# A change to a kernel

A Trainium2 kernel in raw Bass. Each change is traced through the code before it is run; then its result is given, and at the end why.

## The inputs

From the reference program:

~~~python
kernel_name = 'mk_seq_postln_d1_jaxref_r4_b1f5cf'
_drawn_inputs = setup_inputs
def setup_inputs(seed: int=0):
    np.random.seed(seed)
    _w = jnp.asarray
    def _L0_attn_setup():
        import jax, jax.numpy as jnp
        import numpy as np
        B, SQ, HIDDEN = (2, 512, 512)
        HEADS, GROUPS, KVC = (16, 4, 128)
        HPG = HEADS // GROUPS
        LAYER_INDEX = 1
        SCALE = KVC ** (-0.5)
        key = jax.random.key(seed)
        k1, k2, k3, k4 = jax.random.split(key, 4)
        return {'x': jax.random.normal(k1, (B, SQ, HIDDEN), jnp.float32), 'w_q': jax.random.normal(k2, (HIDDEN, HEADS * KVC), jnp.float32) * 0.02, 'w_kv': jax.random.normal(k3, (HIDDEN, 2 * GROUPS * KVC), jnp.float32) * 0.02, 'w_dense': jax.random.normal(k4, (HEADS * KVC, HIDDEN), jnp.float32) * 0.02}
    _L0_attn_in = _L0_attn_setup()
    def _L0_ffn_setup():
        import jax, jax.numpy as jnp
        import numpy as np
        D_MODEL = 512
        D_EXPERT = 2048
        EPS = 1e-08
        def ternary_quant(w):
            scale = jnp.mean(jnp.abs(w)) + EPS
            q = jnp.clip(jnp.round(w / scale), -1.0, 1.0) * scale
            return w + jax.lax.stop_gradient(q - w)
        key = jax.random.key(seed)
        k_x, k_up, k_gate, k_down = jax.random.split(key, 4)
        std_in = 1.0 / np.sqrt(D_MODEL)
        std_exp = 1.0 / np.sqrt(D_EXPERT)
        return {'x': jax.random.normal(k_x, (4, 512, D_MODEL), dtype=jnp.float32), 'W_up': jax.random.normal(k_up, (D_EXPERT, D_MODEL), dtype=jnp.float32) * std_in, 'W_gate': jax.random.normal(k_gate, (D_EXPERT, D_MODEL), dtype=jnp.float32) * std_in, 'W_down': jax.random.normal(k_down, (D_MODEL, D_EXPERT), dtype=jnp.float32) * std_exp}
    _L0_ffn_in = _L0_ffn_setup()
    _d = {'L0_attn_x': _L0_attn_in['x'], 'L0_attn_w_q': _L0_attn_in['w_q'], 'L0_attn_w_kv': _L0_attn_in['w_kv'], 'L0_attn_w_dense': _L0_attn_in['w_dense'], 'L0_ffn_W_up': _L0_ffn_in['W_up'], 'L0_ffn_W_gate': _L0_ffn_in['W_gate'], 'L0_ffn_W_down': _L0_ffn_in['W_down']}
    _x0 = _d['L0_attn_x']
    _d['L0_attn_x'] = jax.random.normal(jax.random.fold_in(jax.random.key(seed), 1), (4, 512, 512), dtype=_x0.dtype)
    del _x0
    return _d
def setup_inputs(seed=0):
    import zlib
    import numpy as np
    out = dict(_drawn_inputs(seed))
    spreads = {}
    factors = {'L0_attn_w_q': 6.013}
    for name, (base, spread) in spreads.items():
        noise = np.random.default_rng([zlib.crc32(name.encode()), seed]).standard_normal(out[name].shape)
        drawn = base * np.exp(spread * noise) if base else spread * noise
        out[name] = jnp.asarray(drawn.astype(out[name].dtype))
    for name, factor in factors.items():
        out[name] = (out[name] * factor).astype(out[name].dtype)
    return out
~~~

## The kernel

This version passes the check below. Parts that the changes do not touch are left out, as marked.

~~~python
from contextlib import ExitStack
import concourse.bass as bass
from concourse import mybir
F32 = mybir.dt.float32
F32R = mybir.dt.float32r
ALU = mybir.AluOpType
ACT = mybir.ActivationFunctionType
P = 128
B = 4
S = 512
D = 512
KT = D // P
G = 4
HPG = 4
DH = 128
E = 2048
C = 4
ET = E // C // P
QT = S // P
N = B * HPG
# ... lines 21 to 28 left out
PT_AT = {0: 0, 1: 512, 3: 896, 2: 1024}
PT_CHUNKS = (((0,), 0, 512), ((1, 3), 512, 512), ((2,), 1024, 256))
RAW = 5
FRAW = 4
def layer(nc, x, x_t, w_q, w_k, w_v, w_dense, w_up, w_gate, w_down, out):
    with ExitStack() as ctx:
# ... lines 35 to 38 left out
        xt_hi = sb("xt_hi", [P, KT, B * S], F32R)
        xt_lo = sb("xt_lo", [P, KT, B * S], F32R)
        resid = sb("resid", [P, B * QT, D])
        wa_hi = sb("wa_hi", [P, HPG, KT * P], F32R)
        wa_lo = sb("wa_lo", [P, HPG, KT * P], F32R)
        wd_hi = sb("wd_hi", [P, HPG, D], F32R)
# ... lines 45 to 49 left out
        raw = sb("raw", [P, RAW, 512])
        fraw = sb("fraw", [P, FRAW, 512])
# ... lines 52 to 55 left out
        vt = sb("vt", [P, S])
# ... lines 57 to 61 left out
        mid_hi = sb("mid_hi", [P, 2, HPG, S], F32R)
        mid_lo = sb("mid_lo", [P, 2, HPG, S], F32R)
        mask = sb("mask", [P, S], mybir.dt.bfloat16)
        ident = sb("ident", [P, P])
# ... lines 66 to 73 left out
        scales = sb("scales", [P, 4])
        thr = sb("thr", [P, 4])
        nthr = sb("nthr", [P, 4])
# ... lines 77 to 79 left out
        rstd = sb("rstd", [P, QT])
        power = sb("power", [P, QT])
# ... lines 82 to 92 stand in the diff
        fraw_landed = [sem(f"fraw_landed{i}") for i in range(FRAW)]
        resid_loaded = sem("resid_loaded")
# ... lines 95 to 109 left out
        v_ready = sem("v_ready")
        scores_ready = sem("scores_ready")
# ... lines 112 to 125 left out
        masked = sem("masked")
# ... lines 127 to 130 left out
        out_added = sem("out_added")
        abs_added = sem("abs_added")
        tot_done = sem("tot_done")
        step = sem("step")
# ... lines 135 to 143 left out
        x1t_ready = sem("x1t_ready")
        x1t_hi = sem("x1t_hi")
        x1t_split = sem("x1t_split")
        below_done = sem("below_done")
        tern_done = sem("tern_done")
        up_ready = sem("up_ready")
        gate_ready = sem("gate_ready")
        down_ready = sem("down_ready")
        silu_done = sem("silu_done")
        hid_done = sem("hid_done")
        hid_hi = sem("hid_hi")
        hid_split = sem("hid_split")
# ... lines 156 to 178 left out
        def parts(piece):
            kind, i, j = piece
            at = slice(i * S, (i + 1) * S)
# ... lines 182 to 188 left out
        def source(piece, g):
            kind, ahead_by, j = piece
            if kind == "x":
# ... lines 192 to 197 stand in the diff
        def _(sp):
            def release(piece):
# ... lines 200 to 251 left out
        def _(pool):
# ... lines 253 to 262 left out
            def wait_apart():
                pool.sem_inc(pool_passed, 1)
# ... lines 265 to 292 left out
            with pool.Fori(0, G) as g:
                for n in range(N):
# ... lines 295 to 299 left out
                    if n in when:
                        with pool.If(g < G - 1):
                            for m in when[n]:
                                kind, _, j = ahead[m]
# ... lines 304 to 310 left out
            def one_over_std(at, tiles, before):
                pool.wait_ge(stats_done, tiles)
# ... lines 313 to 320 stand in the diff
        def _(act):
            copy = nc.scalar.copy
            for s in (pt_hi_done, ctx_hi, abs_done):
                act.sem_inc(s, START)
            for m, piece in enumerate(on_vector):
                s = slot_of["first", piece]
                act.wait_ge(raw_landed[s], landed_at["first", piece])
                copy(parts(piece)[0], raw[:, s, :]).then_inc(first_hi, 1)
# ... lines 329 to 332 left out
            def pt_evacuate(head, chunk):
                _, at, w = PT_CHUNKS[chunk]
# ... lines 335 to 339 left out
            def next_q(g, n):
                act.wait_ge(q_ready, g * N + n + 2)
                copy(qt_hi[:], ps[:, Q_BANK, :]).then_inc(q_hi, 1)
            def next_k(g, b):
                act.wait_ge(k_ready, g * B + b + 2)
                copy(kt_hi[:], ps[:, OUT_BANK, :]).then_inc(k_hi, 1)
            def load_ffn(at, n):
                which, et = divmod(n, ET)
                act.dma_start(fraw[:, n % FRAW, :], (w_up, w_gate, w_down)[which][at, et]).then_inc(
# ... lines 349 to 364 stand in the diff
                    else:
                        with act.If(g > 0):
                            pt_evacuate(g * N + n, 0)
                            pt_evacuate(g * N + n, 1)
                    if n:
                        pt_evacuate(g * N + n, 2)
# ... lines 371 to 380 stand in the diff
                        nc.scalar.activation(t, t, ACT.Exp, bias=negmax[:, n % 2, i:i + 1], scale=SCALE,
                                             accum_out=rowsum[:, n % 2, i:i + 1]).then_inc(exp_done, 1)
                    if n < N - 1:
                        next_q(g, n)
# ... lines 385 to 390 stand in the diff
                        else:
                            with act.If(g < G - 1):
                                next_k(g, b)
                    if h == 0:
                        act.wait_ge(vt_ready, g * B + b + 1)
                        copy(vt[:], ps[:, OUT_BANK, :]).then_inc(vt_copied, 1)
# ... lines 397 to 404 left out
                    if n < 3 * ET:
                        which, et = divmod(n, ET)
                        s = n % FRAW
                        act.wait_ge(fraw_landed[s], g * 16 * (3 * ET // FRAW) + 16 * (n // FRAW + 1))
                        act.wait_ge(abs_added, START + g)
                        nc.scalar.activation(fraw[:, s, :], fraw[:, s, :], ACT.Abs,
                                             accum_out=abs_part[:, which, et:et + 1]).then_inc(abs_done, 1)
                        if n + FRAW - 1 < 3 * ET:
                            act.wait_ge(abs_done, START + g * 3 * ET + n)
                            load_ffn(g, n + FRAW - 1)
                        else:
# ... lines 416 to 435 stand in the diff
            hidden_high(0, 1)
# ... lines 437 to 448 stand in the diff
                    if b:
                        silu(c, u)
                        hidden_high(c, u)
                    else:
                        with act.If(c > 0):
                            silu(c, u)
# ... lines 455 to 462 stand in the diff
                dve.sem_inc(s, START)
            links = [0]
            def link(ins):
                links[0] += 1
                ins.then_inc(step, 1)
                dve.wait_ge(step, links[0])
            def low(lo, src, hi):
                return nc.vector.tensor_tensor(lo, src, hi.bitcast(F32), ALU.subtract)
# ... lines 471 to 479 left out
            def pt_low(head, chunk):
                _, at, w = PT_CHUNKS[chunk]
                dve.wait_ge(pt_hi_done, START + head * 3 - 2 + chunk)
                low(pt_lo[:, at:at + w], ps[:, PT_BANKS[chunk], 0:w], pt_hi[:, at:at + w]).then_inc(pt_split, 1)
            def ctx_low(head, b, h):
                dve.wait_ge(ctx_hi, START + head)
                low(mid_lo[:, b % 2, h, :], ps[:, CTX_BANK, :], mid_hi[:, b % 2, h, :]).then_inc(ctx_split, 1)
            def next_q(g, n):
                dve.wait_ge(q_hi, g * N + n + 2)
                low(qt_lo[:], ps[:, Q_BANK, :], qt_hi[:]).then_inc(q_split, 1)
# ... lines 490 to 507 stand in the diff
                for t in range(QT):
                    aggregate(t, (batches + 1) * QT)
            def normalise(b, t):
                r = resid[:, b * QT + t, :]
                nc.vector.tensor_scalar(r, r, mv[:, t, 0:1], rstd[:, t:t + 1], ALU.subtract,
                                        ALU.mult).then_inc(ln_done, 1)
            def batch_normalise(b, batches):
# ... lines 515 to 541 stand in the diff
                link(nc.vector.tensor_scalar(thr[:, 0:3], scales[:, 0:3], 0.5, None, ALU.mult))
                link(nc.vector.tensor_scalar(nthr[:, 0:3], scales[:, 0:3], -0.5, None, ALU.mult))
                link(nc.vector.tensor_tensor(scales[:, 3:4], scales[:, 1:2], scales[:, 2:3], ALU.mult))
            def early_ffn(n):
                if n in (7, 11):
                    batch_stats((n - 7) // 4, (n - 7) // 4)
                if n in (8, 12):
                    batch_normalise((n - 8) // 4, (n - 8) // 4)
                if n == 12:
                    dve.wait_ge(abs_added, START + G)
# ... lines 552 to 571 stand in the diff
                    else:
# ... lines 573 to 575 left out
                    for a, i in enumerate(TILE_ORDER):
# ... lines 577 to 580 left out
                        nc.vector.tensor_tensor_reduce(
                            out=probs[:, n % 2, S_SBUF[i]:S_SBUF[i] + w], in0=flat[:, S_PSUM[i]:S_PSUM[i] + w],
                            in1=mask[:, S - w:S], scale=1.0, scalar=NEG, op0=ALU.add, op1=ALU.max,
                            accum_out=rowmax[:, n % 2, i:i + 1]).then_inc(masked, 1)
                    dve.wait_ge(masked, START + (g * N + n) * 4 + 4)
                    nc.vector.tensor_scalar(negmax[:, n % 2, :], rowmax[:, n % 2, :], -SCALE, None,
                                            ALU.mult).then_inc(negmax_done, 1)
                    if n:
                        pt_low(g * N + n, 2)
# ... lines 590 to 595 stand in the diff
                            add_out(g * N + (b - 1) * QT + tiles[0] + 1, b - 1, tiles[0])
                        else:
                            with dve.If(g > 0):
                                add_out(g * N - QT + tiles[0] + 1, B - 1, tiles[0])
# ... lines 600 to 614 left out
                    for i in TILE_ORDER:
                        t = probs[:, n % 2, S_SBUF[i]:S_SBUF[i] + P * (i + 1)]
                        nc.vector.tensor_scalar(t, t, rinv[:, n % 2, i:i + 1], None, ALU.mult).then_inc(normed, 1)
                    if tiles:
                        if b:
                            add_out(g * N + (b - 1) * QT + tiles[1] + 1, b - 1, tiles[1])
# ... lines 621 to 629 stand in the diff
                        else:
# ... lines 631 to 637 left out
                    if h == 0:
                        dve.wait_ge(v_hi_done, g * B + b + 1)
                        low(v_lo[:], ps[:, OUT_BANK, :], v_hi[:]).then_inc(v_split, 1)
            def add_down(tiles, b, t, bank):
                dve.wait_ge(down_ready, START + tiles)
# ... lines 643 to 689 stand in the diff
                                dve.wait_ge(down_added, START + c * N + b * QT)
                                batch_stats(b - 1, B + b - 1)
# ... lines 692 to 726 stand in the diff
                if t < QT:
                    add_down(C * N - QT + t + 1, B - 1, t, DOWN_BANKS[t])
                    dve.wait_ge(down_added, START + C * N - QT + t + 1)
                    take_stats(B - 1, t)
# ... lines 731 to 737 left out
        def _(pe):
            mm = nc.tensor.matmul
            for s in (pt_ready, out_ready, down_ready, ctx_ready):
                pe.sem_inc(s, START)
            def product(bank_ap, terms):
                for n, (w, v) in enumerate(terms):
                    last = mm(bank_ap, w, v, start=n == 0, stop=n == len(terms) - 1)
                return last
            def project(bank, w_hi, w_lo, b):
                at = slice(b * S, (b + 1) * S)
# ... lines 748 to 758 left out
            def transpose_chunk(par, chunk):
                js, _, _ = PT_CHUNKS[chunk]
                at = 0
                for j in js:
                    for i in range(j, QT):
                        last = nc.tensor.transpose(ps[:, PT_BANKS[chunk], at:at + P],
# ... lines 765 to 767 left out
            def transposes_ab(heads, par):
                pe.wait_ge(normed, START + heads * 4 + 4)
                pe.wait_ge(pt_split, START + heads * 3)
                transpose_chunk(par, 0)
                transpose_chunk(par, 1)
# ... lines 773 to 775 left out
            def pv(heads, batches):
# ... lines 777 to 780 left out
                for j in (0, 1, 3, 2):
                    w = S - j * P
                    at = PT_AT[j]
                    for v, p in ((v_hi, pt_hi), (v_hi, pt_lo), (v_lo, pt_hi)):
                        last = mm(ps[:, CTX_BANK, j * P:S], v[:, j * P:(j + 1) * P], p[:, at:at + w],
# ... lines 786 to 795 stand in the diff
                        (mid_lo[:, par, h, at], wd_hi[:, h, :]))]).then_inc(out_ready, 1)
            need = {p: n + 1 for n, p in enumerate(on_vector)}
            for k in range(KT):
                pe.wait_ge(first_split, need["x", 0, k])
                at = slice(k * P, (k + 1) * P)
                for n, (w, v) in enumerate(((wk_hi, xt_hi), (wk_hi, xt_lo), (wk_lo, xt_hi))):
                    last = mm(ps[:, OUT_BANK, :], w[:, at], v[:, k, 0:S], start=k + n == 0,
                              stop=k == KT - 1 and n == 2)
            last.then_inc(k_ready, 1)
            pe.wait_ge(first_split, need["q", 0, 0])
# ... lines 806 to 828 stand in the diff
                        with pe.If(g > 0):
                            transposes_ab(g * N + n - 1, (n - 1) % 2)
                    pe.wait_ge(q_split, g * N + n + 1)
                    if h == 0:
                        pe.wait_ge(k_split, g * B + b + 1)
                    pe.wait_ge(masked, START + (g * N + n) * 4)
                    for i in TILE_ORDER:
                        at, w = slice(i * P, (i + 1) * P), P * (i + 1)
                        last = product(flat[:, S_PSUM[i]:S_PSUM[i] + w], [
                            (qt_hi[:, at], kt_hi[:, 0:w]), (qt_hi[:, at], kt_lo[:, 0:w]), (qt_lo[:, at], kt_hi[:, 0:w])])
                        if i:
                            last.then_inc(scores_ready, 1)
                    if n:
                        transposes_c(g * N + n - 1, (n - 1) % 2)
# ... lines 843 to 853 stand in the diff
                            if first:
# ... lines 855 to 875 left out
                        next_q()
# ... lines 877 to 882 stand in the diff
                        if b < B - 1:
                            pe.wait_ge(out_added, START + g * N + b * QT)
                            k_project(b + 1)
                        else:
                            with pe.If(g < G - 1):
                                pe.wait_ge(out_added, START + g * N + b * QT)
# ... lines 889 to 901 left out
                    if h == 0:
                        pe.wait_ge(vt_copied, g * B + b + 1)
# ... lines 904 to 956 stand in the diff
                    for v in (mid_hi, mid_lo):
                        last = mm(ps[:, DOWN_BANKS[t % 2] if bank is None else bank, :], v[:, par, et, at], wd_hi[:, et, :],
                                  start=et == 0 and v is mid_hi, stop=et == ET - 1 and v is mid_lo)
                return last
            def down_tile(tiles, par, t):
                pe.wait_ge(down_added, START + tiles - (t if t < 2 else 1))
                down(par, t).then_inc(down_ready, 1)
            with pe.Fori(0, C) as c:
                for u in range(N):
# ... lines 966 to 977 stand in the diff
                                if b == 1:
                                    pe.wait_ge(tern_done, (c + 1) * 3 * ET)
                                    pe.wait_ge(out_added, START + G * N)
# ... lines 981 to 983 left out
                    else:
                        with pe.If(c > 0):
# ... lines 986 to 994 stand in the diff
            for t in (0, 1):
                down(par, t, (0, 1, 2), DOWN_BANKS[t])
            pe.wait_ge(hid_split, START + C * N)
            for t in range(QT):
                down(par, t, (3,) if t < 2 else range(ET), DOWN_BANKS[t]).then_inc(down_ready, 1)
# ... lines 1000 to 1025 left out
~~~

## The check

Each version is built for the chip and then run in the instruction-level simulator with its race detector on. The run must end, and the outputs must be finite and agree with the reference within bounds. A version can fail by a data race, a semaphore race, a deadlock, NaN or inf, wrong values, a read of memory that it has not written, or a refusal by the build. The simulator fills memory that was never written with NaN and refuses most reads of bytes that still belong to an earlier tile.

## Change 1, to the kernel above

~~~diff
--- before.py
+++ after.py
@@ -82,11 +82,25 @@
         ps = ctx.enter_context(nc.psum_tensor("ps", [P, 8, 512], F32))
         flat = ps[:, :, :].rearrange("p a b -> p (a b)")
         PT_BANKS, Q_BANK, CTX_BANK, OUT_BANK = (3, 4, 3), 5, 6, 7
-        UP_BANKS, GATE_BANKS, DOWN_BANKS, LN_BANKS = (0, 1), (2, 5), (6, 7, 3, 4), (3, 4)
-        X1_BANKS = (OUT_BANK, Q_BANK)
+        UP_BANKS, GATE_BANKS, DOWN_BANKS, X1_BANKS = (7, 0), (5, 2), (6, 1, 3, 4), (3, 4)
         TOT = ps[:, 1, 384:387]
+        x1_pieces = ([(b, k, t, 2, ps[:, 1, 256:512]) for b, ks in ((0, range(KT)), (1, (0, 1)))
+                      for k in ks for t in (0, 2)]
+                     + [(b, k, 0, QT, ps[:, X1_BANKS[k % 2], :]) for b in (1, 2, 3) for k in range(KT)
+                        if (b, k) >= (1, 2)])
+        N_HALF = sum(p[3] == 2 for p in x1_pieces)
+        early_x1 = {(9, 0): 0, (9, 1): 1, (9, 2): 2, (10, 0): 3, (10, 1): 4, (10, 2): 5, (11, 0): 6, (12, 0): 7,
+                    (14, 0): 8, (14, 1): 9, (14, 2): 10, (15, 0): 11}
+        def x1_pieces_of(b, ks=range(KT)):
+            return [m for m, p in enumerate(x1_pieces) if p[0] == b and p[1] in ks and m >= N_HALF]
+        def x1_count(b, k):
+            return max(m for m, p in enumerate(x1_pieces) if p[:2] == (b, k)) + 1
+        def x1_tokens(m):
+            b, _, t, n, _ = x1_pieces[m]
+            return slice(b * S + t * P, b * S + (t + n) * P)
         sil = probs[:, 0, 0:1024].rearrange("p (a s) -> p a s", a=2)
-        hid = [raw[:, 0, :], raw[:, 1, :]]
+        hid = [raw[:, n, :] for n in (0, 1)]
+        below = [raw[:, n, :] for n in (2, 3, 4)]
         x_nat = x.rearrange("b (t p) d -> b p t d", p=P)
         out_nat = out.rearrange("b (t p) d -> b p t d", p=P)
         raw_landed = [sem(f"raw_landed{i}") for i in range(RAW)]
@@ -192,6 +206,8 @@
                 return x_t[ahead_by, j]
             at = after(g, G) if ahead_by else g
             return {"k": w_k, "v": w_v}[kind][at] if kind in "kv" else {"q": w_q, "d": w_dense}[kind][at, j]
+        LANDED0 = 16 * (G * 3 * ET // FRAW)
+        PER_C = 16 * (3 * ET // FRAW)
         START = 5
         block = ctx.enter_context(nc.Block())
         @block.sync
@@ -313,8 +329,34 @@
                 nc.gpsimd.tensor_scalar(std[:, at], mv[:, at, 1], LN_EPS, None, ALU.add).then_inc(std_done, 1)
                 pool.wait_ge(std_done, before + 1)
                 nc.gpsimd.tensor_tensor(rstd[:, at], std[:, at], power[:, at], ALU.pow).then_inc(rstd_done, 1)
-            for batches in range(2 * B - 1):
+            def batch_one_over_std(batches):
                 one_over_std(slice(0, QT), (batches + 1) * QT, batches)
+            def compare_below(which, base, m, pieces):
+                pool.wait_ge(fraw_landed[m % FRAW], base + LANDED0 + 16 * (m // FRAW + 1))
+                if m >= len(below):
+                    pool.wait_ge(tern_done, pieces - len(below) + 1)
+                wait_apart()
+                nc.gpsimd.tensor_scalar(below[m % len(below)], fraw[:, m % FRAW, :], nthr[:, which:which + 1], None,
+                                        ALU.is_lt).then_inc(below_done, 1)
+            batch_one_over_std(0)
+            batch_one_over_std(1)
+            pool.wait_ge(step, 4)
+            for m in range(6):
+                compare_below(m % 2, 0, m, m)
+            batch_one_over_std(2)
+            for m in (6, 7):
+                compare_below(m % 2, 0, m, m)
+            with pool.Fori(0, C) as c:
+                for m in range(2 * ET, 3 * ET):
+                    compare_below(2, c * PER_C, m, c * 3 * ET + m)
+                with pool.If(c < 1):
+                    batch_one_over_std(3)
+                with pool.If(c < C - 1):
+                    for m in range(3 * ET, 5 * ET):
+                        compare_below(m % 2, c * PER_C, m, c * 3 * ET + m)
+                with pool.If(c > C - 2):
+                    for batches in range(B, 2 * B - 1):
+                        batch_one_over_std(batches)
             for t in range(QT):
                 one_over_std(slice(t, t + 1), (2 * B - 1) * QT + t + 1, 2 * B - 1 + t)
         @block.scalar
@@ -349,16 +391,28 @@
                     fraw_landed[n % FRAW], 16)
             for n in range(FRAW - 1):
                 load_ffn(0, n)
-            def x1_high(b, k, bank):
-                act.wait_ge(x1t_ready, b * KT + k + 1)
-                copy(xt_hi[:, k, b * S:(b + 1) * S], ps[:, bank, :]).then_inc(x1t_hi, 1)
+            def x1_high(m):
+                act.wait_ge(x1t_ready, m + 1)
+                copy(xt_hi[:, x1_pieces[m][1], x1_tokens(m)], x1_pieces[m][4]).then_inc(x1t_hi, 1)
+            def early(g, n, place):
+                if (n, place) in early_x1:
+                    with act.If(g > G - 2):
+                        x1_high(early_x1[n, place])
+            def silu(c, u):
+                act.wait_ge(up_ready, c * N + u + 1)
+                if u >= 2:
+                    act.wait_ge(hid_done, START + c * N + u - 1)
+                nc.scalar.activation(sil[:, u % 2, :], ps[:, UP_BANKS[u % 2], :], ACT.Silu,
+                                     scale=scales[:, 0:1]).then_inc(silu_done, 1)
+            def hidden_high(c, u):
+                b, et = divmod(u, ET)
+                act.wait_ge(hid_done, START + c * N + u + 1)
+                copy(mid_hi[:, b % 2, et, :], hid[u % 2]).then_inc(hid_hi, 1)
             with act.Fori(0, G) as g:
                 for n in range(N):
                     b, h = divmod(n, HPG)
                     before = (b, h - 1) if h else ((b - 1) % B, HPG - 1)
-                    if n == N - 1:
-                        with act.If(g > G - 2):
-                            x1_high(0, 0, X1_BANKS[0])
+                    early(g, n, 0)
                     if n:
                         pt_evacuate(g * N + n, 0)
                         pt_evacuate(g * N + n, 1)
@@ -371,10 +425,7 @@
                     else:
                         with act.If(g > 0):
                             pt_evacuate(g * N + n, 2)
-                    if n == N - 1:
-                        with act.If(g > G - 2):
-                            x1_high(0, 1, X1_BANKS[1])
-                            x1_high(0, 2, X1_BANKS[0])
+                    early(g, n, 1)
                     act.wait_ge(negmax_done, g * N + n + 1)
                     for i in TILE_ORDER:
                         t = probs[:, n % 2, S_SBUF[i]:S_SBUF[i] + P * (i + 1)]
@@ -385,6 +436,9 @@
                     else:
                         with act.If(g < G - 1):
                             next_q(g, n)
+                        with act.If(g > G - 2):
+                            silu(0, 0)
+                    early(g, n, 2)
                     if h == 3:
                         if b < B - 1:
                             next_k(g, b)
@@ -416,20 +470,8 @@
                             with act.If(g < G - 1):
                                 act.wait_ge(abs_done, START + g * 3 * ET + n)
                                 load_ffn(after(g, G), n + FRAW - 1 - 3 * ET)
-            def silu(c, u):
-                act.wait_ge(up_ready, c * N + u + 1)
-                if u >= 2:
-                    act.wait_ge(hid_done, START + c * N + u - 1)
-                nc.scalar.activation(sil[:, u % 2, :], ps[:, UP_BANKS[u % 2], :], ACT.Silu,
-                                     scale=scales[:, 0:1]).then_inc(silu_done, 1)
-            def hidden_high(c, u):
-                b, et = divmod(u, ET)
-                act.wait_ge(hid_done, START + c * N + u + 1)
-                copy(mid_hi[:, b % 2, et, :], hid[u % 2]).then_inc(hid_hi, 1)
-            x1_high(0, 3, X1_BANKS[1])
             pt_evacuate(G * N, 0)
             pt_evacuate(G * N, 1)
-            silu(0, 0)
             hidden_high(0, 0)
             pt_evacuate(G * N, 2)
             silu(0, 1)
@@ -437,12 +479,10 @@
             ctx_evacuate(G * N, B - 1, HPG - 1)
             silu(0, 2)
             hidden_high(0, 2)
-            for k in (0, 1):
-                x1_high(1, k, LN_BANKS[k % 2])
+            for m in x1_pieces_of(1):
+                x1_high(m)
             silu(0, 3)
             hidden_high(0, 3)
-            for k in (2, 3):
-                x1_high(1, k, LN_BANKS[k % 2])
             with act.Fori(0, C) as c:
                 for u in range(N):
                     b, et = divmod(u, ET)
@@ -455,8 +495,8 @@
                             hidden_high(c, u)
                     if et < 2 and 0 < b < B - 1:
                         with act.If(c < 1):
-                            for k in (2 * et, 2 * et + 1):
-                                x1_high(b + 1, k, LN_BANKS[k % 2])
+                            for m in x1_pieces_of(b + 1, (2 * et, 2 * et + 1)):
+                                x1_high(m)
         @block.vector
         def _(dve):
             for s in (pt_split, ctx_split, out_added, down_added, masked, normed, v_split, abs_added, hid_done, hid_split):
@@ -490,18 +530,18 @@
             def next_k(g, b):
                 dve.wait_ge(k_hi, g * B + b + 2)
                 low(kt_lo[:], ps[:, OUT_BANK, :], kt_hi[:]).then_inc(k_split, 1)
-            def add_out(tiles, b, t):
+            def add_out(tiles, b, t, bank=OUT_BANK):
                 dve.wait_ge(out_ready, START + tiles)
                 dve.wait_ge(resid_loaded, 16 * B)
                 r = resid[:, b * QT + t, :]
-                nc.vector.tensor_tensor(r, ps[:, OUT_BANK, :], r, ALU.add).then_inc(out_added, 1)
+                nc.vector.tensor_tensor(r, ps[:, bank, :], r, ALU.add).then_inc(out_added, 1)
             def take_stats(b, t):
                 nc.vector.bn_stats(stats[:, t, :], resid[:, b * QT + t, :]).then_inc(bn_done, 1)
             def aggregate(t, tiles):
                 dve.wait_ge(bn_done, tiles)
                 nc.vector.bn_aggr(mv[:, t, :], stats[:, t, :]).then_inc(stats_done, 1)
-            def batch_stats(b, batches):
-                for t in range(QT):
+            def batch_stats(b, batches, started=0):
+                for t in range(started, QT):
                     take_stats(b, t)
                 if batches:
                     dve.wait_ge(ln_done, batches * QT)
@@ -515,27 +555,19 @@
                 dve.wait_ge(rstd_done, batches + 1)
                 for t in range(QT):
                     normalise(b, t)
-            def x1_low(b, k, bank):
-                dve.wait_ge(x1t_hi, b * KT + k + 1)
-                low(xt_lo[:, k, b * S:(b + 1) * S], ps[:, bank, :],
-                    xt_hi[:, k, b * S:(b + 1) * S]).then_inc(x1t_split, 1)
-            def ternary(which, et, base, m, pieces):
-                src = fraw[:, m % FRAW, :]
-                dst = (wa_hi, wa_lo, wd_hi)[which][:, et, :]
-                dve.wait_ge(fraw_landed[m % FRAW], base + LANDED0 + 16 * (m // FRAW + 1))
-                if m:
-                    dve.wait_ge(tern_done, pieces)
-                nc.vector.tensor_scalar(vt[:], src, nthr[:, which:which + 1], None, ALU.is_lt).then_inc(below_done, 1)
+            def x1_low(m):
+                dve.wait_ge(x1t_hi, m + 1)
+                k, at = x1_pieces[m][1], x1_tokens(m)
+                low(xt_lo[:, k, at], x1_pieces[m][4], xt_hi[:, k, at]).then_inc(x1t_split, 1)
+            def ternary(which, et, m, pieces):
                 dve.wait_ge(below_done, pieces + 1)
-                nc.vector.scalar_tensor_tensor(dst, src, thr[:, which:which + 1], vt[:], ALU.is_gt,
+                nc.vector.scalar_tensor_tensor((wa_hi, wa_lo, wd_hi)[which][:, et, :], fraw[:, m % FRAW, :],
+                                               thr[:, which:which + 1], below[m % len(below)], ALU.is_gt,
                                                ALU.subtract).then_inc(tern_done, 1)
-            LANDED0 = 16 * (G * 3 * ET // FRAW)
             def first_ternary(m):
                 et, w = divmod(m, 2)
                 dve.wait_ge(q_ready, (G - 1) * N + N - HPG + et + 1)
-                if m == 0:
-                    dve.wait_ge(v_ready, G * B)
-                ternary(w, et, 0, m, m)
+                ternary(w, et, m, m)
             def ffn_scales():
                 dve.wait_ge(tot_ready, 1)
                 link(nc.vector.tensor_scalar(scales[:, 0:3], TOT, 1.0 / (D * E), QUANT_EPS, ALU.mult, ALU.add))
@@ -552,20 +584,32 @@
                     nc.vector.tensor_reduce(abs_sum[:, 0:3], abs_tot[:], mybir.AxisListType.X, ALU.add).then_inc(tot_done, 1)
                 if n == 13:
                     ffn_scales()
-                    first_ternary(0)
                 if n == 14:
                     first_ternary(2)
                     first_ternary(3)
                 if n == 15:
-                    x1_low(0, 1, X1_BANKS[1])
-                    x1_low(0, 2, X1_BANKS[0])
+                    for t in range(3):
+                        take_stats(2, t)
+            def early(g, n, place):
+                if (n, place) in early_x1:
+                    with dve.If(g > G - 2):
+                        x1_low(early_x1[n, place])
+            def hidden(c, u):
+                dve.wait_ge(silu_done, c * N + u + 1)
+                dve.wait_ge(gate_ready, c * N + u + 1)
+                if u >= 2:
+                    dve.wait_ge(hid_split, START + c * N + u - 1)
+                nc.vector.tensor_tensor(hid[u % 2], ps[:, GATE_BANKS[u % 2], :], sil[:, u % 2, :],
+                                        ALU.mult).then_inc(hid_done, 1)
+            def hidden_low(c, u):
+                b, et = divmod(u, ET)
+                dve.wait_ge(hid_hi, c * N + u + 1)
+                low(mid_lo[:, b % 2, et, :], hid[u % 2], mid_hi[:, b % 2, et, :]).then_inc(hid_split, 1)
             with dve.Fori(0, G) as g:
                 for n in range(N):
                     b, h = divmod(n, HPG)
                     before = (b, h - 1) if h else ((b - 1) % B, HPG - 1)
-                    if n == N - 1:
-                        with dve.If(g > G - 2):
-                            x1_low(0, 0, X1_BANKS[0])
+                    early(g, n, 0)
                     if n:
                         pt_low(g * N + n, 0)
                         pt_low(g * N + n, 1)
@@ -590,6 +634,7 @@
                     else:
                         with dve.If(g > 0):
                             pt_low(g * N + n, 2)
+                    early(g, n, 1)
                     tiles = {1: (0, 1), 2: (2, 3)}.get(h)
                     if tiles:
                         if b:
@@ -621,9 +666,13 @@
                         else:
                             with dve.If(g > 0):
                                 add_out(g * N - QT + tiles[1] + 1, B - 1, tiles[1])
-                    if n in (13, 14):
+                    early(g, n, 2)
+                    if n >= 13:
                         with dve.If(g > G - 2):
-                            first_ternary({13: 1, 14: 4}[n])
+                            for m in {13: (0, 1), 14: (4,), 15: ()}[n]:
+                                first_ternary(m)
+                            if n == N - 1:
+                                hidden(0, 0)
                     if h == 3:
                         if b < B - 1:
                             next_k(g, b)
@@ -643,47 +692,45 @@
                 r = resid[:, b * QT + t, :]
                 nc.vector.scalar_tensor_tensor(r, ps[:, bank, :], scales[:, 3:4], r,
                                                ALU.mult, ALU.add).then_inc(down_added, 1)
-            def hidden(c, u):
-                dve.wait_ge(silu_done, c * N + u + 1)
-                dve.wait_ge(gate_ready, c * N + u + 1)
-                if u >= 2:
-                    dve.wait_ge(hid_split, START + c * N + u - 1)
-                nc.vector.tensor_tensor(hid[u % 2], ps[:, GATE_BANKS[u % 2], :], sil[:, u % 2, :],
-                                        ALU.mult).then_inc(hid_done, 1)
-            def hidden_low(c, u):
-                b, et = divmod(u, ET)
-                dve.wait_ge(hid_hi, c * N + u + 1)
-                low(mid_lo[:, b % 2, et, :], hid[u % 2], mid_hi[:, b % 2, et, :]).then_inc(hid_split, 1)
-            x1_low(0, 3, X1_BANKS[1])
-            first_ternary(5)
             pt_low(G * N, 0)
             pt_low(G * N, 1)
-            hidden(0, 0)
             hidden_low(0, 0)
+            first_ternary(5)
             pt_low(G * N, 2)
             hidden(0, 1)
+            batch_stats(2, 2, started=3)
             hidden_low(0, 1)
             ctx_low(G * N, B - 1, HPG - 1)
             first_ternary(6)
             first_ternary(7)
-            add_out(G * N - 3, B - 1, 0)
+            batch_normalise(2, 2)
+            add_out(G * N - 3, B - 1, 0, DOWN_BANKS[0])
             hidden(0, 2)
             hidden_low(0, 2)
-            add_out(G * N - 2, B - 1, 1)
-            for k in (0, 1):
-                x1_low(1, k, LN_BANKS[k % 2])
-            add_out(G * N - 1, B - 1, 2)
+            add_out(G * N - 2, B - 1, 1, DOWN_BANKS[1])
+            for m in x1_pieces_of(1):
+                x1_low(m)
+            add_out(G * N - 1, B - 1, 2, DOWN_BANKS[0])
             hidden(0, 3)
             hidden_low(0, 3)
-            add_out(G * N, B - 1, 3)
-            for k in (2, 3):
-                x1_low(1, k, LN_BANKS[k % 2])
-            batch_stats(2, 2)
-            batch_normalise(2, 2)
+            add_out(G * N, B - 1, 3, DOWN_BANKS[1])
             with dve.Fori(0, C) as c:
-                PER_C = 16 * (3 * ET // FRAW)
                 for u in range(N):
                     b, et = divmod(u, ET)
+                    if u in (3, 4):
+                        turn = [(2, e, 2 * ET + e) for e in ((0, 1) if u == 3 else (2, 3))]
+                    elif b == B - 1:
+                        turn = [(w, et, 3 * ET + 2 * et + w) for w in (0, 1)]
+                    else:
+                        turn = None
+                    def next_ternary(a):
+                        which, e, m = turn[a]
+                        if which == 2:
+                            dve.wait_ge(down_ready, START + c * N)
+                            ternary(which, e, m, c * 3 * ET + m)
+                        else:
+                            with dve.If(c < C - 1):
+                                ternary(which, e, m, c * 3 * ET + m)
                     def slot():
                         if et == 3 and b:
                             with dve.If(c > C - 2):
@@ -692,35 +739,33 @@
                         hidden(c, u)
                         for t in {1: (0, 1), 2: (2, 3)}.get(et, ()):
                             add_down(c * N + (b - 1) * QT + t + 1, (b - 1) % B, t, DOWN_BANKS[t % 2])
-                        hidden_low(c, u)
                     if b:
                         slot()
                     else:
                         with dve.If(c > 0):
                             slot()
+                    if turn:
+                        next_ternary(0)
+                    if b:
+                        hidden_low(c, u)
+                    else:
+                        with dve.If(c > 0):
+                            hidden_low(c, u)
+                    if turn:
+                        next_ternary(1)
                     if et == 0 and b > 1:
                         with dve.If(c > C - 2):
                             batch_normalise(b - 2, B + b - 2)
                     if et < 2 and 0 < b < B - 1:
                         with dve.If(c < 1):
-                            for k in (2 * et, 2 * et + 1):
-                                x1_low(b + 1, k, LN_BANKS[k % 2])
+                            for m in x1_pieces_of(b + 1, (2 * et, 2 * et + 1)):
+                                x1_low(m)
                     if b == 1 and et >= 2:
                         with dve.If(c < 1):
                             if et == 2:
                                 batch_stats(3, 3)
                             else:
                                 batch_normalise(3, 3)
-                    if u in (3, 4):
-                        dve.wait_ge(down_ready, START + c * N)
-                        for e in (0, 1) if u == 3 else (2, 3):
-                            m = 2 * ET + e
-                            ternary(2, e, c * PER_C, m, c * 3 * ET + m)
-                    if b == B - 1:
-                        with dve.If(c < C - 1):
-                            for w in (0, 1):
-                                m = 3 * ET + 2 * et + w
-                                ternary(w, et, c * PER_C, m, c * 3 * ET + m)
             batch_normalise(B - 2, 2 * B - 2)
             done = (2 * B - 1) * QT
             for t in range(QT + 1):
@@ -786,10 +831,10 @@
                                   start=n == 0, stop=n == 3 * QT - 1)
                         n += 1
                 last.then_inc(ctx_ready, 1)
-            def out_tile(tiles, par, t):
+            def out_tile(tiles, par, t, bank=OUT_BANK):
                 pe.wait_ge(out_added, START + tiles)
                 at = slice(t * P, (t + 1) * P)
-                product(ps[:, OUT_BANK, :], [
+                product(ps[:, bank, :], [
                     t for h in range(HPG) for t in (
                         (mid_hi[:, par, h, at], wd_hi[:, h, :]),
                         (mid_hi[:, par, h, at], wd_lo[:, h, :]),
@@ -806,23 +851,42 @@
             q_project(0, 0)
             pe.wait_ge(first_split, len(on_vector))
             pe.wait_ge(consts, 5)
-            def x1_transpose(b, k, bank):
+            def x1_transpose(m):
+                b, k, t0, n, bank = x1_pieces[m]
                 pe.wait_ge(ln_done, (b + 1) * QT)
-                for t in range(QT):
-                    last = nc.tensor.transpose(ps[:, bank, t * P:(t + 1) * P],
-                                               resid[:, b * QT + t, k * P:(k + 1) * P], ident[:])
+                if m < N_HALF:
+                    pe.wait_ge(x1t_split, m)
+                elif b > 1 or k > 3:
+                    pe.wait_ge(x1t_split, m - 1)
+                for t in range(n):
+                    last = nc.tensor.transpose(bank[:, t * P:(t + 1) * P],
+                                               resid[:, b * QT + t0 + t, k * P:(k + 1) * P], ident[:])
                 last.then_inc(x1t_ready, 1)
+            def early(g, n, place):
+                if (n, place) in early_x1:
+                    with pe.If(g > G - 2):
+                        if early_x1[n, place] == 8:
+                            pe.wait_ge(step, 1)
+                        x1_transpose(early_x1[n, place])
+            def half(bank, w, b):
+                at = slice(b * S, (b + 1) * S)
+                return product(ps[:, bank, :], [
+                    (w[:, k * P:(k + 1) * P], v[:, k, at]) for k in range(KT) for v in (xt_hi, xt_lo)])
+            def up(u):
+                b, et = divmod(u, ET)
+                half(UP_BANKS[u % 2], wa_hi[:, et, :], b).then_inc(up_ready, 1)
+            def gate(u):
+                b, et = divmod(u, ET)
+                half(GATE_BANKS[u % 2], wa_lo[:, et, :], b).then_inc(gate_ready, 1)
             with pe.Fori(0, G) as g:
                 for n in range(N):
                     b, h = divmod(n, HPG)
+                    early(g, n, 0)
                     if n == 3 * ET + 1:
                         with pe.If(g > G - 2):
                             pe.wait_ge(tot_done, 1)
+                            pe.wait_ge(x1t_split, 8)
                             mm(TOT, ones[:], abs_sum[:, 0:3], start=True, stop=True).then_inc(tot_ready, 1)
-                    if n == N - 1:
-                        with pe.If(g > G - 2):
-                            pe.wait_ge(out_added, START + (G - 1) * N + (B - 1) * QT)
-                            x1_transpose(0, 0, X1_BANKS[0])
                     if n:
                         transposes_ab(g * N + n - 1, (n - 1) % 2)
                     else:
@@ -843,11 +907,7 @@
                     else:
                         with pe.If(g > 0):
                             transposes_c(g * N + n - 1, (n - 1) % 2)
-                    if n == N - 1:
-                        with pe.If(g > G - 2):
-                            x1_transpose(0, 1, X1_BANKS[1])
-                            pe.wait_ge(x1t_split, 1)
-                            x1_transpose(0, 2, X1_BANKS[0])
+                    early(g, n, 1)
                     tiles = {1: (0, 1), 2: (2, 3)}.get(h)
                     def out_of_batch_before(t, first):
                         if b:
@@ -877,6 +937,13 @@
                     else:
                         with pe.If(g < G - 1):
                             next_q()
+                        with pe.If(g > G - 2):
+                            pe.wait_ge(x1t_split, x1_count(0, KT - 1))
+                            pe.wait_ge(tern_done, 2)
+                            pe.wait_ge(out_added, START + (G - 1) * N + (B - 1) * QT)
+                            up(0)
+                            gate(0)
+                    early(g, n, 2)
                     if tiles:
                         out_of_batch_before(tiles[1], False)
                     if h == 3:
@@ -904,53 +971,29 @@
                         for t in range(QT):
                             last = nc.tensor.transpose(ps[:, OUT_BANK, t * P:(t + 1) * P], vt[:, t * P:(t + 1) * P], ident[:])
                         last.then_inc(v_ready, 1)
-            def half(bank, w, b, ks=range(KT)):
-                at = slice(b * S, (b + 1) * S)
-                for k in ks:
-                    for v in (xt_hi, xt_lo):
-                        last = mm(ps[:, bank, :], w[:, k * P:(k + 1) * P], v[:, k, at],
-                                  start=k == 0 and v is xt_hi, stop=k == KT - 1 and v is xt_lo)
-                return last
-            def up(u, ks=range(KT)):
-                b, et = divmod(u, ET)
-                return half(UP_BANKS[u % 2], wa_hi[:, et, :], b, ks)
-            def gate(u, ks=range(KT)):
-                b, et = divmod(u, ET)
-                return half(GATE_BANKS[u % 2], wa_lo[:, et, :], b, ks)
-            pe.wait_ge(x1t_split, 2)
-            x1_transpose(0, 3, X1_BANKS[1])
+            transposes_ab(G * N - 1, (N - 1) % 2)
+            pe.wait_ge(tern_done, 4)
             pe.wait_ge(masked, START + G * N * 4)
-            pe.wait_ge(tern_done, 2)
-            pe.wait_ge(x1t_split, 3)
-            up(0, (0, 1, 2))
-            gate(0, (0, 1, 2))
-            transposes_ab(G * N - 1, (N - 1) % 2)
-            pe.wait_ge(x1t_split, KT)
-            up(0, (3,)).then_inc(up_ready, 1)
-            gate(0, (3,)).then_inc(gate_ready, 1)
-            pe.wait_ge(tern_done, 4)
-            up(1).then_inc(up_ready, 1)
+            up(1)
             transposes_c(G * N - 1, (N - 1) % 2)
-            gate(1).then_inc(gate_ready, 1)
+            gate(1)
             pv(G * N - 1, G * B)
             pe.wait_ge(tern_done, 6)
             pe.wait_ge(hid_done, START + 1)
-            up(2).then_inc(up_ready, 1)
+            up(2)
             pe.wait_ge(ctx_split, START + G * N)
-            out_tile(G * N - 4, (B - 1) % 2, 0)
-            gate(2).then_inc(gate_ready, 1)
-            out_tile(G * N - 3, (B - 1) % 2, 1)
-            for k in (0, 1):
-                x1_transpose(1, k, LN_BANKS[k % 2])
+            pe.wait_ge(x1t_split, N_HALF)
+            out_tile(G * N - 4, (B - 1) % 2, 0, DOWN_BANKS[0])
+            gate(2)
+            out_tile(G * N - 3, (B - 1) % 2, 1, DOWN_BANKS[1])
+            for m in x1_pieces_of(1):
+                x1_transpose(m)
             pe.wait_ge(tern_done, 8)
             pe.wait_ge(hid_done, START + 2)
-            up(3).then_inc(up_ready, 1)
-            out_tile(G * N - 2, (B - 1) % 2, 2)
-            gate(3).then_inc(gate_ready, 1)
-            out_tile(G * N - 1, (B - 1) % 2, 3)
-            for k in (2, 3):
-                pe.wait_ge(x1t_split, KT + k - 1)
-                x1_transpose(1, k, LN_BANKS[k % 2])
+            up(3)
+            out_tile(G * N - 2, (B - 1) % 2, 2, DOWN_BANKS[0])
+            gate(3)
+            out_tile(G * N - 1, (B - 1) % 2, 3, DOWN_BANKS[1])
             def down(par, t, ets=range(ET), bank=None):
                 at = slice(t * P, (t + 1) * P)
                 for et in ets:
@@ -966,12 +1009,12 @@
                     b, et = divmod(u, ET)
                     def slot():
                         if et == 0:
-                            pe.wait_ge(x1t_split, (b + 1) * KT)
+                            pe.wait_ge(x1t_split, x1_count(b, KT - 1))
                         pe.wait_ge(hid_done, START + c * N + (u - 1 if u >= 2 else 0))
                         if b == 0:
                             pe.wait_ge(tern_done, c * 3 * ET + 2 * et + 2)
-                        up(u).then_inc(up_ready, 1)
-                        gate(u).then_inc(gate_ready, 1)
+                        up(u)
+                        gate(u)
                         for t in {1: (0, 1), 2: (2, 3)}.get(et, ()):
                             if t == 0:
                                 pe.wait_ge(hid_split, START + c * N + b * ET)
@@ -986,9 +1029,8 @@
                             slot()
                     if et < 2 and 0 < b < B - 1:
                         with pe.If(c < 1):
-                            for k in (2 * et, 2 * et + 1):
-                                pe.wait_ge(x1t_split, (b + 1) * KT + k - 1)
-                                x1_transpose(b + 1, k, LN_BANKS[k % 2])
+                            for m in x1_pieces_of(b + 1, (2 * et, 2 * et + 1)):
+                                x1_transpose(m)
             pe.wait_ge(down_added, START + C * N - QT)
             par = (B - 1) % 2
             pe.wait_ge(hid_split, START + C * N - 1)
~~~

### Trace

1. Hunks in order.
- Banks: `UP_BANKS` (7,0), `GATE_BANKS` (5,2), `DOWN_BANKS` (6,1,3,4), `X1_BANKS` (3,4). `x1_pieces` has 12 half pieces in `ps[:, 1, 256:512]` and 10 full pieces in banks 3/4. Adds `early_x1`, and `below` = `raw` slots 2 to 4.
- `LANDED0` and `PER_C` move up.
- Pool: takes the `is_lt` compare (`fraw_landed`, `tern_done`, `below_done`, `step`), interleaved with `batch_one_over_std`.
- Act: `x1_high(m)` and `early`; `silu(0, 0)` moves into n=15.
- Dve: `add_out` gains a bank, `batch_stats` gains `started`; `x1_low(m)`; `ternary` loses its compare; `take_stats(2, 0..2)` at n=15; `hidden(0, 0)` moves; the tail and C loop are reordered.
- Pe: `out_tile` gains a bank; `x1_transpose(m)`; `pe.wait_ge(x1t_split, 8)` before `TOT`; `up(0)` and `gate(0)` at n=15; the tail is reordered.

2. Piece counts. Batch 0 gives m 0..7, batch 1 with k 0,1 gives m 8..11, so `N_HALF` = 12. Full pieces: (1,2)=12, (1,3)=13, batch 2 = 14..17, batch 3 = 18..21. `x1_count(b, 3)` = 8, 14, 18, 22. All three engines issue m in rising order, so the waits for `m + 1` match.

3. Does the half bank collide with the score tiles? `S_PSUM` is left out (lines 21 to 28). `TOT` at columns 384:387 of bank 1 passes today, but that only shows those columns are free. The Trainium skill, "PSUM — Partial Sum Buffer", states that two engines on one bank and quadrant collide even at disjoint columns. On pe, piece 1 at (9,1) follows the score matmuls and, beside `ln_done` ≥ 4, waits only `x1t_split` ≥ 1. Dve places `x1_low(0)` at (9,0), before the masked reads of n=9, so that wait does not order those reads. If a score tile lives in bank 1, the transpose of piece 1 runs beside dve's read of it. The four tiles need 128+256+384+512 = 1280 columns in banks 0 to 2. The 512 tile fills one bank, 384+128 fill another, and 256 is left alone in a bank, which fits the free half 256:512 of bank 1. Bank 1 then holds a score tile. The same question applies to act's `x1_high(0)`: it waits only `x1t_ready` ≥ 1, while pe's score matmuls of n=9 wait `q_split` and `masked`.

4. Testing the act read. Pe's `transposes_ab(n-1)` waits `pt_split`, from the head before. `q_split` ≥ g*N+n+1 comes from `next_q` at n-1. Neither follows `x1_high(0)`. At (9,0), pe writes piece 0, then the AB transposes, then the scores. Act copies bank 1 columns 256:512 as soon as `x1t_ready` = 1, and dve's `x1_low(0)` reads it after that. Nothing printed makes the score write into bank 1 wait for either read. The addresses are disjoint, but the bank and quadrants are shared. The existing `TOT` case already has a score write to bank 1 at n=13 beside dve's read in `ffn_scales`, called from `early_ffn`, whose call site is left out, so it cannot settle how this case is treated. The suspicion stays open and depends on the unseen `S_PSUM`.

5. Same-address order in the half bank. Piece m waits `x1t_split` ≥ m, which closes reuse against both readers. `TOT` waits `x1t_split` ≥ 8 and `tot_done`. Piece 8 waits `step` ≥ 1, the first link, which reads `TOT`. Whether `links` is already nonzero is hidden, but `pool.wait_ge(step, 4)` agrees with the four links of `ffn_scales`. Score matmuls with `start` clear only written-bits, and the transposes overwrite.

6. Deadlock around n=9..15. Piece 0 needs `ln_done` ≥ 4, from `batch_normalise(0)` at dve n=8. Piece 8 needs `ln_done` ≥ 8, from n=12. `TOT` at pe n=13 needs `x1_low(7)` at dve (12,0), which comes earlier. At place 1, pe transposes after chunk C, act copies after `pt_evacuate(.., 2)`, and dve runs after `pt_low(.., 2)`, so the order is consistent. At place 2, pe runs after `next_q` and act after its `next_q` copy, with no cycle in sight.

7. Are `xt_hi`/`xt_lo` of batches 0 and 1 overwritten too early? At g=3, n=9 is batch 2, and projections read batches 2 and 3 from then on. Pe's earlier reads of batch 0 precede the transpose that raises `x1t_ready`, and matmuls complete in order by the Trainium skill, "TensorE: Matmul & The Clock Gate". Closed by `act.wait_ge(x1t_ready, m + 1)`.

8. Pool's compares. m=0..2 need only landed data and `step` ≥ 4. m=3 needs `tern_done` ≥ 1, from dve n=13. m=5 needs 3, from n=14. `batch_one_over_std(2)` needs `stats_done` 12, from the dve tail after `first_ternary(5)`; m=6,7 follow, before `first_ternary(6)`. In c=0, m=8..11 need `tern_done` up to 9 (dve u=3), `batch_one_over_std(3)` needs dve u=6, and the normalise comes at u=7. At c=3, `tern_done` for m=11 is 36+9 = 45 at u=3, before the batch stats at u=7. No cycle appears. `is_lt` on SBUF operands breaks no pool memory rule. `raw` slots 2 to 4 were weight staging; their last readers are in lines left out.

9. Removed wait `dve.wait_ge(v_ready, G * B)` guarded `vt`, which `ternary` no longer writes. It may also have covered pe's read of V weights; the V projection lines are left out. `q_ready` ≥ 61+et covers each q slot of `wa_hi`.

10. `take_stats(2, t)` at n=15 reads `resid` tiles of batch 2, written by `add_out` at n=13 (tiles 0,1) and n=14 (tiles 2,3). The printed lines carry no `out_added` wait. The earlier `batch_stats(0, 0)` at n=7 has the same distance; in both, dve's own wait for `masked` stands between the adds and the stats and orders them, and for the first three tiles an ordering path also runs through pe's waits on `out_added` and the later `scores_ready`. Tile 2 is added mid n=14, and pe's out tile 3 waits for it before the n=15 scores. Stopping at three tiles fits that path. The write to `stats` follows `aggregate` of batch 1, through `rstd_done`.

11. Tail banks. `up(0)` in bank 7 waits `out_added` START+60. `gate(0)` in bank 5 depends on the q reads of n=15, covered by `q_split`. `up(1)` in bank 0 and `gate(1)` in bank 2 follow `masked`. `up(2)` and `gate(2)` follow `hid_done` START+1. Out tiles alternate banks 6 and 1, after `ctx_split` and `x1t_split` ≥ 12. Pieces 12 and 13 in banks 3/4 follow `pv`, which consumed the split P.

12. `sil` aliases `probs[:, 0, 0:1024]`. `silu(0, 0)` at act n=15 overwrites parity 0, head 14, whose transposes precede `up(0)` on pe; `up_ready` closes it.

13. Weighing. Counts and cycles close on the printed lines. What remains open is steps 3 and 4: repeated unordered accesses to bank 1 by pe, act and dve at disjoint columns. That rests on an unseen layout, and the passing code appears to carry a similar `TOT` access in the same bank. No printed line shows a same-byte race. The riskiest new same-byte access is the half bank reused twelve times, closed by `pe.wait_ge(x1t_split, m)`. A pass is forecast narrowly, with a bank conflict as the likeliest failure.

Verdict before the run: it passes the check (chance of passing: 52 in 100).

### Result

The version failed with a data race.

~~~text
PsumBankConflict: PSUM bank conflict (core 0): Activation READ(ps) and the earlier PE WRITE(ps) both use PSUM bank 1, partitions 0-31, and nothing orders them: the earlier instruction is PE instruction #3675 and engine Activation is only synchronized with PE instructions through #3658.
Prior Instruction I-4367 :  PE Matmult out=[dt.float32@ps_set+512:[[4096, 128], [1, 256]]] in=[dt.float32r@kt_hi_set:[[512, 128], [1, 256]], dt.float32r@qt_lo_set+128:[[512, 128], [1, 128]]] start_tensor_calc=False stop_tensor_calc=True tile_size=(128, 128) tile_position=(0, 0)  update:S[scores_ready]++1
Current Instruction I-1122 : ACT TensorCopy wait:S[x1t_ready]>=1 out=[dt.float32r@xt_hi_set:[[8192, 128], [1, 256]]] in=[dt.float32@ps_set+768:[[4096, 128], [1, 256]]]  update:S[x1t_hi]++1
~~~

## Trying a fix

Steps 3 and 4 found this: `ps_set+512` is score tile 1, written by PE #3675, and `ps_set+768` is piece 0, read by `x1_high(0)`; Activation knows PE through #3658. Scores must wait for `x1t_split`, and half-piece transposes for `masked`, because (9,1) has the reverse conflict.

~~~diff
--- before.py
+++ after.py
@@ -866,4 +866,5 @@
                 if (n, place) in early_x1:
                     with pe.If(g > G - 2):
+                        pe.wait_ge(masked, START + ((G - 1) * N + n + min(place, 1)) * 4)
                         if early_x1[n, place] == 8:
                             pe.wait_ge(step, 1)
@@ -896,4 +897,8 @@
                     if h == 0:
                         pe.wait_ge(k_split, g * B + b + 1)
+                    issued = sum(at < (n, 1) for at in early_x1)
+                    if issued:
+                        with pe.If(g > G - 2):
+                            pe.wait_ge(x1t_split, issued)
                     pe.wait_ge(masked, START + (g * N + n) * 4)
                     for i in TILE_ORDER:
~~~

Each score write in heads 9 to 15 of the last group now follows both reads of every issued piece: counts 1, 4, 7, 8, 8, 9, 12. Each half-piece transpose follows the mask reads of the latest scores. Act and dve reach their matching places without needing those later PE writes, so no cycle appears. The main risk is a second fault in the moved tail, in Pool's use of `raw`, or in left-out lines. Chance of passing: 72 in 100.

The patched version passed the check.

The run bears out the missing order in bank 1: the patched version passed, though it was not run on a chip. The waits cure the fault and keep all twelve half pieces and their places. They give up the overlap of scores with piece reads, for the score tiles in the other banks too. The `x1t_split` wait at n=13 repeats the one before `TOT`. The `masked` waits, and the conflict claimed for (9,1), were not tested alone.

## Why change 1 failed

The Trainium skill, "PSUM — Partial Sum Buffer", gives the rule: two engines on one bank and quadrant at the same time collide even at disjoint columns. Before the change the early pieces used banks 7 and 5, so none shared a bank with the scores. A chip is harmed too where the accesses overlap: `PSUM_COLLISION` is raised and colliding reads mostly return wrong data.

The trace in hindsight. Steps 3 and 4 named the exact pair, and step 3 already derived "Bank 1 then holds a score tile." Step 4 then retreated: "The suspicion stays open and depends on the unseen `S_PSUM`." It hardly did: 1280 columns exceed the 1024 of banks 0 and 2, and banks 3 to 7 are assigned in the printed line, so a score tile in bank 1 follows almost certainly. The page that step 3 cites makes the unordered pair a fault.

Step 13 discounted it because "the passing code appears to carry a similar `TOT` access" and "No printed line shows a same-byte race". The first leaned on an ordering never checked: the call site of `early_ffn` is not printed, and likely comes after dve's `masked` reads. The second tested bytes where the rule is bank and quadrant. Step 4's premise that a score write already runs beside dve's `TOT` read was false: the version before the change passes a check that reports unordered pairs on a bank, so that read was ordered there.

Step 3's other suspicion, the place-1 transpose beside dve's score reads, is unordered on the printed lines, though the waits of `transposes_c` are left out. The patched version orders it with `masked`.

To carry over. When a change borrows the free columns of a PSUM bank that already holds a live tile, list every access to that bank by each engine and find a wait, or a chain of waits through other engines, between each cross-engine pair that shares a quadrant. Disjoint columns give no protection, so such a pair with nothing to order it is a failure.
